# A change to a kernel

A Trainium2 kernel in raw Bass. Each change is traced through the code before it is run; then its result is given, and at the end why.

## The inputs

From the reference program:

~~~python
kernel_name = 'mk_conv_seq_d2_conv_nchw96_r2_b770cd'
~~~

The reference program's inputs, by name, type and shape:

~~~text
x: float32 [4, 48, 128, 128]
L0_conv_norm1_g: float32 [48]
L0_conv_norm1_b: float32 [48]
L0_conv_qkv_w: float32 [144, 48]
L0_conv_qkv_b: float32 [144]
L0_conv_rpb_table: float32 [225, 4]
L0_conv_proj_w: float32 [48, 48]
L0_conv_proj_b: float32 [48]
L0_conv_norm2_g: float32 [48]
L0_conv_norm2_b: float32 [48]
L0_conv_fc1_w: float32 [192, 48]
L0_conv_fc1_b: float32 [192]
L0_conv_fc2_w: float32 [48, 192]
L0_conv_fc2_b: float32 [48]
L0_conv_rel_idx: int32 [64, 64]
L1_conv_w1: float32 [288, 48]
L1_conv_g1: float32 [288]
L1_conv_b1: float32 [288]
L1_conv_m1: float32 [288]
L1_conv_v1: float32 [288]
L1_conv_wd: float32 [288, 1, 3, 3]
L1_conv_gd: float32 [288]
L1_conv_bd: float32 [288]
L1_conv_md: float32 [288]
L1_conv_vd: float32 [288]
L1_conv_w2: float32 [48, 288]
L1_conv_g2: float32 [48]
L1_conv_b2: float32 [48]
L1_conv_m2: float32 [48]
L1_conv_v2: float32 [48]
~~~

## The kernel

This version passes the check below. Parts that the changes do not touch are left out, as marked.

~~~python
from contextlib import ExitStack
import numpy as np
import concourse.bass as bass
from concourse import mybir
F32 = mybir.dt.float32
I32 = mybir.dt.int32
ALU = mybir.AluOpType
ACT = mybir.ActivationFunctionType
AX_X = mybir.AxisListType.X
P = 128
B, C, H, W = 4, 48, 128, 128
WS, NH = 8, 4
HD = C // NH
NT = WS * WS
EPS = 1e-5
ONE = 64
GW = 64
PAIRS = GW // (2 * WS)
TOK = PAIRS * 2 * NT
GROUPS = B * (H // WS) * (W // GW)
VB = 2 * 2 * HD
NB = 96
MID = 112
HID0 = 4 * C
HID1 = 288
PH, PW = 8, 8
PIN, POUT = (PH + 2) * (PW + 2), PH * PW
PC, PR = 8, 16
PATCHES = PC * PR
MROWS = 112
HALF = PC * PW
SC = HALF + 2
CH = 96
CHUNKS = HID1 // CH
TCH = 32
LOADS = CH // TCH
TAPROW = 32
HALVES = B * 2
STRIPS = GROUPS // 2
EXPANDS = PATCHES // 4
DEPTHS = CH // 4
def wait(eng, sem, n):
    if not isinstance(n, int) or n >= 1:
        eng.wait_ge(sem, n)
def bc(ap, axis, n):
    a = ap.unsqueeze(axis)
    shape = list(a.shape)
    shape[axis] = n
    return a.broadcast_to(shape)
def prepare_tables(nc, d, block, scratch, psum, kb, kb_set):
    ctx = ExitStack()
    sb = lambda n, s, t=F32: ctx.enter_context(nc.sbuf_tensor(n, s, t))
    sem = lambda n: ctx.enter_context(nc.semaphore(n))
    ids = sb("ids", [P, NT * NT], I32)
    table, number = sb("table", [P, 2, NH]), sb("number", [P, 2])
    taps = sb("taps", [P, HID1])
    gd, vd, md, bd = (sb(n, [TAPROW + 1, HID1]) for n in ("gd", "vd", "md", "bd"))
    sd, shift = sb("sd", [TAPROW + 1, HID1]), sb("shift", [TAPROW + 1, HID1])
    eps = sb("eps_d", [P, 1])
    size = [POUT * P, CH * POUT]
    places = scratch[:, 0:size[0]].rearrange("q (o i) -> q o i", o=POUT)
    onehot = scratch[:, size[0]:size[0] + 2 * NT * NT].rearrange("q (t n) -> q t n", t=2)
    idsf = scratch[:, size[0] + 2 * NT * NT:size[0] + 3 * NT * NT]
    bias = idsf[0:NH, :]
    mats = [scratch[:, size[0] + size[1] * k:size[0] + size[1] * (k + 1)].rearrange("q (c o) -> q c o", o=POUT)
            for k in range(2)]
    cleared, loaded, ids_loaded, cast = sem("t_cleared"), sem("t_loaded"), sem("ids_loaded"), sem("ids_cast")
    hot, looked_up, copied, stored, kb_loaded = (
        sem(n) for n in ("hot", "looked_up", "b_copied", "b_stored", "kb_loaded"))
    bn_loaded, table_loaded = sem("bn_loaded"), sem("table_loaded")
    root, scaled = sem("d_root"), sem("d_scaled")
    mat_ready, copied_v, copied_a = sem("mat_ready"), sem("mat_cv"), sem("mat_ca")
    mats_stored = [sem(f"mat_stored{k}") for k in range(2)]
    K = TAPROW + 1
    UNIT = 4
    NU = POUT // UNIT
    BLOCKS = NT * NT // 512
    @block.gpsimd
    def _(pool):
        for n, (t, value) in enumerate(((eps[:, :], EPS), (table[:, :, :], 0.0), (taps[:, :], 0.0),
                                       (places, 0.0))):
            nc.gpsimd.memset(t, value).then_inc(cleared, 1)
            pool.wait_ge(cleared, n + 1)
    @block.sync
    def _(sp):
        for dst, src in ((ids[:, :], d["rel_idx"].partition_broadcast(P)), (number[:, :], d["number"])):
            sp.dma_start(dst, src).then_inc(ids_loaded, 16)
        for t, n in ((vd, "vd"), (gd, "gd"), (md, "md"), (bd, "bd")):
            sp.dma_start(t[:, :], d[n].partition_broadcast(K)).then_inc(bn_loaded, 16)
        sp.wait_ge(cleared, 2)
        for t, rows in ((0, slice(0, P)), (1, slice(P, d["table"].shape[0]))):
            sp.dma_start(table[0:rows.stop - rows.start, t, :], d["table"][rows, :]).then_inc(table_loaded, 16)
        sp.wait_ge(cleared, 4)
        sp.dma_start(taps[0:9, :], d["wd"]).then_inc(loaded, 16)
        sp.dma_start(places[0:K, :, :], d["places"]).then_inc(loaded, 16)
        sp.wait_ge(copied, BLOCKS)
        sp.dma_start(d["rel_bias"], bias).then_inc(stored, 16)
        sp.wait_ge(stored, 16)
        sp.wait_ge(*kb_set)
        for s in range(2):
            for h in range(NH):
                src = d["rel_bias"][h].rearrange("(n m) -> n m", m=NT)
                sp.dma_start(kb[s][0:NT, :, h, :], bc(src, 1, 2 * PAIRS)).then_inc(kb_loaded, 16)
        for c in range(CHUNKS):
            sp.wait_ge(copied_v, NU // 2 * (c + 1))
            sp.wait_ge(copied_a, NU // 2 * (c + 1))
            for u in range(LOADS):
                sp.dma_start(d["conv_mats"][LOADS * c + u], mats[c % 2][0:MROWS, TCH * u:TCH * u + TCH, :])\
                    .then_inc(mats_stored[c % 2], 16)
    def mats_free(eng, c):
        if c == 1:
            eng.wait_ge(stored, 16)
        if c >= 2:
            eng.wait_ge(mats_stored[c % 2], 16 * LOADS * (c // 2))
    @block.vector
    def _(dve):
        dve.wait_ge(ids_loaded, 32)
        nc.vector.tensor_copy(idsf, ids[:, :]).then_inc(cast, 1)
        dve.wait_ge(cast, 1)
        for t in range(2):
            nc.vector.tensor_scalar(onehot[:, t, :], idsf, number[:, t:t + 1], None, ALU.is_equal).then_inc(hot, 1)
        dve.wait_ge(root, 1)
        nc.vector.reciprocal(vd[:, :], sd[:, :]).then_inc(scaled, 1)
        dve.wait_ge(scaled, 1)
        nc.vector.tensor_tensor(sd[:, :], vd[:, :], gd[:, :], ALU.mult).then_inc(scaled, 1)
        dve.wait_ge(scaled, 2)
        nc.vector.tensor_tensor(md[:, :], md[:, :], sd[:, :], ALU.mult).then_inc(scaled, 1)
        dve.wait_ge(loaded, 32)
        nc.vector.tensor_tensor(taps[0:9, :], taps[0:9, :], sd[0:9, :], ALU.mult).then_inc(scaled, 1)
        dve.wait_ge(scaled, 4)
        nc.vector.tensor_tensor(shift[:, :], bd[:, :], md[:, :], ALU.subtract).then_inc(scaled, 1)
        dve.wait_ge(scaled, 5)
        nc.vector.tensor_copy(taps[TAPROW:K, :], shift[0:1, :]).then_inc(scaled, 1)
        for j in range(0, BLOCKS, 2):
            dve.wait_ge(looked_up, j + 1)
            nc.vector.tensor_copy(bias[:, 512 * j:512 * j + 512], psum[0:NH, j, :]).then_inc(copied, 1)
        for c in range(CHUNKS):
            mats_free(dve, c)
            for u in range(NU * c, NU * (c + 1), 2):
                dve.wait_ge(mat_ready, u + 1)
                j = UNIT * (u % NU)
                nc.vector.tensor_copy(mats[c % 2][0:MROWS, :, j:j + UNIT].rearrange("q c o -> q o c"),
                                      psum[0:MROWS, u % 8, 0:UNIT * CH].rearrange("q (o c) -> q o c", c=CH)).then_inc(copied_v, 1)
    @block.scalar
    def _(act):
        act.wait_ge(bn_loaded, 64)
        act.wait_ge(cleared, 1)
        nc.scalar.activation(sd[:, :], vd[:, :], ACT.Sqrt, bias=eps[0:K, :]).then_inc(root, 1)
        for j in range(1, BLOCKS, 2):
            act.wait_ge(looked_up, j + 1)
            nc.scalar.activation(bias[:, 512 * j:512 * j + 512], psum[0:NH, j, :], ACT.Copy).then_inc(copied, 1)
        for c in range(CHUNKS):
            mats_free(act, c)
            for u in range(NU * c + 1, NU * (c + 1), 2):
                act.wait_ge(mat_ready, u + 1)
                j = UNIT * (u % NU)
                nc.scalar.activation(mats[c % 2][0:MROWS, :, j:j + UNIT].rearrange("q c o -> q o c"),
                                     psum[0:MROWS, u % 8, 0:UNIT * CH].rearrange("q (o c) -> q o c", c=CH), ACT.Copy)\
                    .then_inc(copied_a, 1)
    @block.tensor
    def _(pe):
        pe.wait_ge(table_loaded, 32)
        pe.wait_ge(hot, 2)
        for j in range(BLOCKS):
            for t in range(2):
                mm = nc.tensor.matmul(psum[0:NH, j, :], table[:, t, :], onehot[:, t, 512 * j:512 * j + 512],
                                      start=(t == 0), stop=(t == 1))
            mm.then_inc(looked_up, 1)
        pe.wait_ge(loaded, 32)
        pe.wait_ge(scaled, 6)
        pe.wait_ge(copied, BLOCKS)
        for u in range(CHUNKS * NU):
            if u >= 8:
                pe.wait_ge(copied_a if u % 2 else copied_v, (u - 8) // 2 + 1)
            c, j = u // NU, UNIT * (u % NU)
            for k in range(UNIT):
                mm = nc.tensor.matmul(psum[0:MROWS, u % 8, CH * k:CH * k + CH], places[:, j + k, 0:MROWS],
                                      taps[:, CH * c:CH * c + CH], start=True, stop=True)
            mm.then_inc(mat_ready, 1)
        pe.wait_ge(copied_a, NU // 2 * CHUNKS)
        pe.wait_ge(copied_v, NU // 2 * CHUNKS)
    return ctx, kb_loaded, mats_stored
def attention(nc, d):
    with ExitStack() as ctx:
        sb = lambda n, s, t=F32: ctx.enter_context(nc.sbuf_tensor(n, s, t))
        sem = lambda n: ctx.enter_context(nc.semaphore(n))
        ident = sb("ident", [P, P])
        headmask = sb("headmask", [P, NH])
        eps = sb("eps", [P, 1])
        w_qk = sb("w_qk", [P, 112])
        w_v, w_o = sb("w_v", [P, NB]), sb("w_o", [P, NB])
        qkv_w, qkv_b = sb("qkv_w", [C, 3 * C]), sb("qkv_b", [1, 3 * C])
        lnrow = sb("lnrow", [1, 3 * C])
        ln_g, ln_b = sb("ln_g", [C, 1]), sb("ln_b", [C, 1])
        xs = [sb(f"xs{s}", [C, TOK]) for s in range(2)]
        scratch = sb("scratch", [P, max(GROUPS * PAIRS * C, POUT * P + 2 * CH * POUT)])
        xtok = scratch[:, 0:GROUPS * PAIRS * C].rearrange("q (g p c) -> q g p c", g=GROUPS, p=PAIRS)
        sums, sq_sums, lnv, rstd = ([sb(f"{n}{s}", [P, PAIRS]) for s in range(2)] for n in ("sum", "sqs", "lnv", "rstd"))
        sums2, sq_sums2, lnv2, rstd2 = ([sb(f"{n}{s}", [P, PAIRS]) for s in range(2)] for n in ("sumb", "sqsb", "lnvb", "rstdb"))
        cen = [sb(f"cen{s}", [P, PAIRS, C]) for s in range(2)]
        cen2 = [sb(f"cenb{s}", [P, PAIRS, C]) for s in range(2)]
        sq, sq2 = sb("sq", [P, PAIRS, C]), sb("sqb", [P, PAIRS, C])
        xn = [sb(f"xn{s}", [P, PAIRS, C]) for s in range(2)]
        xnT = [sb(f"xnT{s}", [P, TOK]) for s in range(2)]
        qa = [sb(f"qa{s}", [P, TOK]) for s in range(2)]
        kb = [sb(f"kb{s}", [P, 2 * PAIRS, NH, NT]) for s in range(2)]
        vb = [sb(f"vb{s}", [P, 2 * PAIRS * VB]) for s in range(2)]
# ... lines 208 to 211 left out
        rden = [sb(f"rden{s}", [P, PAIRS * NH]) for s in range(2)]
        oT = sb("oT", [P, TOK])
        mid = [sb(f"mid{s}", [P, PAIRS, MID]) for s in range(2)]
        psum = ctx.enter_context(nc.psum_tensor("psum1", [P, 8, 512], F32))
        ps_s = psum[:, 0:2, :]
        ps_p = psum[:, 2:4, :]
        ps_x = psum[:, 4, :]
        ps_t = psum[0:64, 5, :]
        ps_o = psum[64:P, 5, :]
        ps_k = psum[:, 6, :]
        ps_y = psum[:, 7, :]
        w_loaded, fixed, w_bias, w_ready = sem("w_loaded"), sem("fixed"), sem("w_bias"), sem("w_ready")
        ident_put, lnrow_put = sem("ident_put"), sem("lnrow_put")
        x_loaded = [sem(f"x_loaded{s}") for s in range(2)]
        stored = [sem(f"mid_stored{s}") for s in range(2)]
        x_turned, x_copied, sum_done, cen_done, sq_done, var_done, ln_done, rstd_done, xn_done = (
            sem(n) for n in ("x_turned", "x_copied", "sum_done", "cen_done", "sq_done", "var_done", "ln_done",
                             "rstd_done", "xn_done"))
        xnT_ready, xnT_copied, qk_ready, q_copied, kb_done = (
            sem(n) for n in ("xnT_ready", "xnT_copied", "qk_ready", "q_copied", "kb_done"))
        v_ready, v_copied, s_ready, top_done, sub_done, exp_done = (
            sem(n) for n in ("v_ready", "v_copied", "s_ready", "top_done", "sub_done", "exp_done"))
        pT_ready, pT_copied, o_ready, den_done, rden_done, prob_done, oT_copied, y_ready, res_done = (
            sem(n) for n in ("pT_ready", "pT_copied", "o_ready", "den_done", "rden_done", "prob_done", "oT_copied",
                             "y_ready", "res_done"))
        sum2_done, cen2_done, sq2_done, var2_done, ln2_done, rstd2_done, mid_done = (
            sem(n) for n in ("sum2_done", "cen2_done", "sq2_done", "var2_done", "ln2_done", "rstd2_done", "mid_done"))
        HALF_G = PAIRS * NH // 2
        W_LOADS = 9
        W_FIXED, FIXED = 3, 18
        def has(g):
            return not isinstance(g, int) or 0 <= g < GROUPS
        def schedule(eng, step):
            for i in range(-4, 6):
                step(i, i % 2)
            with eng.Fori(6, GROUPS - 7, 2) as i:
                step(i, 0)
                step(i + 1, 1)
            for i in range(GROUPS - 6, GROUPS + 4):
                step(i, i % 2)
        block = ctx.enter_context(nc.Block(name="attention"))
        @block.gpsimd
        def _(pool):
            constants = [(t[...], 0.0) for t in (w_qk, w_v, w_o)]
            LOADED_INTO = len(constants)
            constants += [(t[...], 0.0) for t in (qa[0], qa[1], xnT[0], xnT[1], oT, vb[0], vb[1], kb[0], kb[1], mid[0], mid[1])]
            constants += [(eps[:, :], EPS)] + [(t[ONE:ONE + 1, :], 1.0) for t in (xnT[0], xnT[1], oT)]
            for n, (t, value) in enumerate(constants):
                nc.gpsimd.memset(t, value).then_inc(fixed, 1)
                pool.wait_ge(fixed, n + 1)
            assert (LOADED_INTO, len(constants)) == (W_FIXED, FIXED)
        @block.scalar
        def _(act):
            act.wait_ge(fixed, W_FIXED)
            for dst, src in ((ident[:, :], d["ident"]), (headmask[:, :], d["headmask"]), (qkv_w[:, :], d["qkv_wT"]),
                             (qkv_b[:, :], d["qkv_b"]), (ln_g[:, :], d["n1_g"]), (ln_b[:, :], d["n1_b"]),
                             (w_o[0:C // 2, 0:C], d["proj_wT"][0:C // 2, :]),
                             (w_o[32:32 + C // 2, 0:C], d["proj_wT"][C // 2:C, :]), (w_o[ONE:ONE + 1, 0:C], d["proj_b"])):
                act.dma_start(dst, src).then_inc(w_loaded, 16)
            for s in range(2):
                act.dma_start(xs[s][:, :], d["x_groups"][s]).then_inc(x_loaded[s], 16)
        @block.vector
        def _(dve):
            nc.vector.memset(ps_o, 0.0)
            dve.wait_ge(fixed, W_FIXED + 2)
            dve.wait_ge(w_loaded, 16 * W_LOADS)
            for s in range(2):
                last = nc.vector.tensor_copy(qa[s][0:NT, :].rearrange("q (n t) -> q n t", n=2 * PAIRS),
                                             bc(ident[0:NT, 0:NT], 1, 2 * PAIRS))
            last.then_inc(ident_put, 1)
            nc.vector.tensor_scalar(w_qk[0:C, 0:C], qkv_w[:, 0:C], ln_g[:, 0:1], HD ** -0.5, ALU.mult, ALU.mult)\
                .then_inc(w_ready, 1)
            nc.vector.tensor_scalar(w_qk[0:C, ONE:ONE + C], qkv_w[:, C:2 * C], ln_g[:, 0:1], None, ALU.mult)\
                .then_inc(w_ready, 1)
            nc.vector.tensor_scalar(w_v[0:C, 0:C], qkv_w[:, 2 * C:3 * C], ln_g[:, 0:1], None, ALU.mult)\
                .then_inc(w_ready, 1)
            dve.wait_ge(w_bias, 1)
            nc.vector.tensor_tensor(lnrow[:, :], ps_x[0:1, 0:3 * C], qkv_b[:, :], ALU.add).then_inc(lnrow_put, 1)
            dve.wait_ge(lnrow_put, 1)
            one = slice(ONE, ONE + 1)
            nc.vector.tensor_scalar(w_qk[one, 0:C], lnrow[:, 0:C], HD ** -0.5, None, ALU.mult).then_inc(w_ready, 1)
            nc.vector.tensor_copy(w_qk[one, ONE:ONE + C], lnrow[:, C:2 * C]).then_inc(w_ready, 1)
            nc.vector.tensor_copy(w_v[one, 0:C], lnrow[:, 2 * C:3 * C]).then_inc(w_ready, 1)
        @block.tensor
        def _(pe):
            pe.wait_ge(w_loaded, 16 * W_LOADS)
            nc.tensor.matmul(ps_x[0:1, 0:3 * C], ln_b[:, :], qkv_w[:, :], start=True, stop=True).then_inc(w_bias, 1)
        tables, kb_loaded, mats_stored = prepare_tables(nc, d, block, scratch, psum, kb, (fixed, FIXED))
        ctx.enter_context(tables)
        @block.sync
        def _(sp):
            def load(g, s):
                if has(g):
                    wait(sp, x_turned, g - 1)
                    sp.dma_start(xs[s][:, :], d["x_groups"][g]).then_inc(x_loaded[s], 16)
            def step(i, s):
                load(i + 6, s)
                if has(i - 4):
                    sp.wait_ge(mid_done, i - 3)
                    sp.dma_start(d["tok_mid"][i - 4], mid[s][:, :, :]).then_inc(stored[s], 16)
            schedule(sp, step)
            for s in range(2):
                sp.wait_ge(stored[s], 16 * (GROUPS // 2))
        @block.tensor
        def _(pe):
            pe.wait_ge(w_ready, 6)
            pe.wait_ge(ident_put, 1)
            pe.wait_ge(fixed, FIXED)
            pe.wait_ge(kb_loaded, 16 * 2 * NH)
            def step(i, s):
                if isinstance(i, int):
                    for sem, g in ((v_copied, i), (x_copied, i + 3), (res_done, i - 3), (oT_copied, i - 2)):
                        if has(g):
                            pe.wait_ge(sem, g + 1)
                if has(i):
                    pe.wait_ge(q_copied, i + 1)
                    pe.wait_ge(kb_done, i + 1)
                    wait(pe, sub_done, i)
                    for n in range(2 * PAIRS):
                        p, w = divmod(n, 2)
                        mm = nc.tensor.matmul(ps_s[NT * w:NT * w + NT, p // 2, 256 * (p % 2):256 * (p % 2) + 256],
                                              qa[s][:, NT * n:NT * n + NT], kb[s][:, n, :, :], start=True, stop=True)
                    mm.then_inc(s_ready, 1)
                if has(i + 1):
                    pe.wait_ge(xnT_copied, i + 2)
                if has(i + 2):
                    pe.wait_ge(xn_done, i + 3)
                if has(i + 1):
                    nc.tensor.matmul(ps_k[0:112, :], w_qk[:, :], xnT[1 - s][:, :], start=True, stop=True)\
                        .then_inc(qk_ready, 1)
                if has(i + 2):
                    for p in range(PAIRS):
                        mm = nc.tensor.transpose(ps_t[0:C, P * p:P * p + P], xn[s][:, p, :], ident[:, :])
                    mm.then_inc(xnT_ready, 1)
                if has(i + 4):
                    pe.wait_ge(x_loaded[s], 8 * (i + 4 - s) + 16)
                    if has(i):
                        pe.wait_ge(v_copied, i + 1)
                if has(i - 1):
                    wait(pe, pT_copied, 2 * i - 2)
                    for p in range(PAIRS):
                        if p % (PAIRS // 2) == 0:
                            pe.wait_ge(prob_done, 2 * i - 1 + p // (PAIRS // 2))
                        for h in range(2):
                            src = prob[1 - s][:, NH * p + 2 * h:NH * p + 2 * h + 2, :]
                            at = 256 * (p % 2) + P * h
                            mm = nc.tensor.transpose(ps_p[:, p // 2, at:at + P], src, ident[:, :])
                        if p % (PAIRS // 2) == 1:
                            mm.then_inc(pT_ready, 1)
                if has(i + 4):
                    for p in range(PAIRS):
                        mm = nc.tensor.transpose(ps_x[:, C * p:C * p + C], xs[s][:, P * p:P * p + P], ident[0:C, 0:C])
                    mm.then_inc(x_turned, 1)
                if has(i - 2):
                    pe.wait_ge(oT_copied, i - 1)
                    wait(pe, res_done, i - 2)
                    for p in range(PAIRS):
                        mm = nc.tensor.matmul(ps_y[:, C * p:C * p + NB], oT[:, P * p:P * p + P], w_o[:, :],
                                              start=True, stop=True)
                    mm.then_inc(y_ready, 1)
                if has(i - 1):
                    pe.wait_ge(pT_copied, 2 * i)
                    for p in range(PAIRS):
                        for w in range(2):
                            for h in range(2):
                                at = VB * (2 * p + h) + 2 * HD * w
                                tok = P * p + NT * w
                                mm = nc.tensor.matmul(ps_o[32 * h:32 * h + 2 * HD, tok:tok + NT], vb[1 - s][:, at:at + 2 * HD],
                                                      probT[:, p, h, NT * w:NT * w + NT], start=True, stop=True)
                    mm.then_inc(o_ready, 1)
                if has(i + 1):
                    if has(i + 4):
                        pe.wait_ge(x_copied, i + 5)
                    for p in range(PAIRS):
                        mm = nc.tensor.matmul(ps_x[:, C * p:C * p + NB], xnT[1 - s][:, P * p:P * p + P], w_v[:, :],
                                              start=True, stop=True)
                    mm.then_inc(v_ready, 1)
            schedule(pe, step)
        @block.vector
        def _(dve):
            def step(i, s):
                def total(k):
                    r = slice(HALF_G * k, HALF_G * (k + 1))
                    nc.vector.tensor_reduce(den[1 - s][:, r], prob[1 - s][:, r, :], AX_X, ALU.add).then_inc(den_done, 1)
                def inverse(k):
                    r = slice(HALF_G * k, HALF_G * (k + 1))
                    dve.wait_ge(den_done, 2 * i - 1 + k)
                    nc.vector.reciprocal(rden[1 - s][:, r], den[1 - s][:, r]).then_inc(rden_done, 1)
# ... lines 400 to 403 left out
                if has(i - 3):
                    dve.wait_ge(y_ready, i - 2)
                    wait(dve, stored[1 - s], 8 * (i - 3 - (1 - s)))
                    x = xtok[:, bass.ds(i - 3, 1), :, :].rearrange("q g p c -> q (g p) c")
                    nc.vector.tensor_tensor(m, ps_y[:, 0:PAIRS * C].rearrange("q (p c) -> q p c", c=C), x, ALU.add)\
                        .then_inc(res_done, 1)
                if has(i - 1):
                    inverse(0)
                    total(1)
                if has(i - 3):
                    dve.wait_ge(res_done, i - 2)
                    nc.vector.tensor_reduce(sums2[1 - s][:, :], m, AX_X, ALU.add).then_inc(sum2_done, 1)
                if has(i - 1):
                    inverse(1)
                if has(i + 3):
                    dve.wait_ge(x_copied, i + 4)
                    x = xtok[:, bass.ds(i + 3, 1), :, :].rearrange("q g p c -> q (g p) c")
                    nc.vector.tensor_reduce(sums[1 - s][:, :], x, AX_X, ALU.add).then_inc(sum_done, 1)
                if has(i - 3):
                    dve.wait_ge(sum2_done, i - 2)
                    nc.vector.scalar_tensor_tensor(cen2[1 - s][:, :, :], bc(sums2[1 - s][:, :], 2, C), -1.0 / C, m,
                                                   ALU.mult, ALU.add).then_inc(cen2_done, 1)
                sc = ps_s[:, :, :].rearrange("q b (h m) -> q (b h) m", m=NT)
                if has(i):
                    dve.wait_ge(s_ready, i + 1)
                    nc.vector.tensor_reduce(top[s][:, :], sc, AX_X, ALU.max).then_inc(top_done, 1)
                if has(i + 3):
                    dve.wait_ge(sum_done, i + 4)
                    x = xtok[:, bass.ds(i + 3, 1), :, :].rearrange("q g p c -> q (g p) c")
                    nc.vector.scalar_tensor_tensor(cen[1 - s][:, :, :], bc(sums[1 - s][:, :], 2, C), -1.0 / C, x,
                                                   ALU.mult, ALU.add).then_inc(cen_done, 1)
                if has(i):
                    dve.wait_ge(top_done, i + 1)
# ... lines 437 to 441 left out
                if has(i + 3):
                    dve.wait_ge(sq_done, i + 4)
                    nc.vector.tensor_reduce(sq_sums[1 - s][:, :], sq[:, :, :], AX_X, ALU.add).then_inc(var_done, 1)
                if has(i - 3):
                    dve.wait_ge(sq2_done, i - 2)
# ... lines 447 to 449 left out
        def _(act):
# ... lines 451 to 457 left out
            def step(i, s):
                if has(i + 1):
                    act.wait_ge(xnT_ready, i + 2)
                    nc.scalar.activation(xnT[1 - s][0:C, :], ps_t[0:C, :], ACT.Copy).then_inc(xnT_copied, 1)
                if has(i - 4):
                    act.wait_ge(var2_done, i - 3)
                    nc.scalar.activation(lnv2[s][:, :], sq_sums2[s][:, :], ACT.Ln, bias=eps[:, :], scale=1.0 / C)\
                        .then_inc(ln2_done, 1)
                if has(i):
                    act.wait_ge(v_ready, i + 1)
                    for h in range(2):
                        for w in range(2):
                            dst = vb[s][NT * h:NT * h + NT, :].rearrange(
                                "q (b w h e) -> q b w h e", w=2, h=2, e=HD)[:, :, w, h, :]
                            src = ps_x[NT * w:NT * w + NT, 0:PAIRS * C].rearrange("q (b h e) -> q b h e", h=2, e=HD)
                            last = nc.scalar.activation(dst, src[:, :, h, :], ACT.Copy)
                    last.then_inc(v_copied, 1)
                if has(i - 4):
                    act.wait_ge(ln2_done, i - 3)
                    nc.scalar.activation(rstd2[s][:, :], lnv2[s][:, :], ACT.Exp, scale=-0.5).then_inc(rstd2_done, 1)
                if has(i - 2):
                    act.wait_ge(o_ready, i - 1)
                    nc.scalar.activation(oT[0:32 + 2 * HD, :], ps_o[0:32 + 2 * HD, :], ACT.Copy).then_inc(oT_copied, 1)
                if has(i + 1):
                    act.wait_ge(qk_ready, i + 2)
                    keys(i, s, range(0, 3))
                if has(i - 1):
                    for k in range(2):
                        act.wait_ge(pT_ready, 2 * i - 1 + k)
                        nc.scalar.activation(probT[:, 2 * k:2 * k + 2, :, :].rearrange("q p h n -> q (p h n)"),
                                             ps_p[:, k, :], ACT.Copy).then_inc(pT_copied, 1)
                if has(i + 4):
                    if isinstance(i, int) and i == 5:
                        act.wait_ge(mats_stored[0], 16 * LOADS * 2)
                        act.wait_ge(mats_stored[1], 16 * LOADS)
                    act.wait_ge(x_turned, i + 5)
                    x = xtok[:, bass.ds(i + 4, 1), :, :].rearrange("q g p c -> q (g p c)")
                    nc.scalar.activation(x, ps_x[:, 0:PAIRS * C], ACT.Copy).then_inc(x_copied, 1)
                if has(i + 1):
                    keys(i, s, range(3, NH)).then_inc(kb_done, 1)
                if has(i):
                    act.wait_ge(sub_done, i + 1)
                    nc.scalar.activation(prob[s][:, :, :], prob[s][:, :, :], ACT.Exp).then_inc(exp_done, 1)
                if has(i + 3):
                    act.wait_ge(var_done, i + 4)
                    nc.scalar.activation(lnv[1 - s][:, :], sq_sums[1 - s][:, :], ACT.Ln, bias=eps[:, :], scale=1.0 / C)\
                        .then_inc(ln_done, 1)
                    act.wait_ge(ln_done, i + 4)
                    nc.scalar.activation(rstd[1 - s][:, :], lnv[1 - s][:, :], ACT.Exp, scale=-0.5).then_inc(rstd_done, 1)
            schedule(act, step)
        @block.gpsimd
        def _(pool):
            def step(i, s):
                if has(i - 1):
                    for k in range(2):
                        r = slice(HALF_G * k, HALF_G * (k + 1))
                        pool.wait_ge(rden_done, 2 * i - 1 + k)
                        nc.gpsimd.tensor_tensor(prob[1 - s][:, r, :], prob[1 - s][:, r, :], bc(rden[1 - s][:, r], 2, NT),
                                                ALU.mult).then_inc(prob_done, 1)
                if has(i - 4):
                    pool.wait_ge(rstd2_done, i - 3)
                    nc.gpsimd.tensor_tensor(mid[s][:, :, 0:C], cen2[s][:, :, :], bc(rstd2[s][:, :], 2, C),
                                            ALU.mult).then_inc(mid_done, 1)
                if has(i - 3):
                    pool.wait_ge(cen2_done, i - 2)
                    nc.gpsimd.tensor_tensor(sq2[:, :, :], cen2[1 - s][:, :, :], cen2[1 - s][:, :, :], ALU.mult)\
                        .then_inc(sq2_done, 1)
                if has(i + 3):
                    pool.wait_ge(cen_done, i + 4)
                    nc.gpsimd.tensor_tensor(sq[:, :, :], cen[1 - s][:, :, :], cen[1 - s][:, :, :], ALU.mult).then_inc(sq_done, 1)
                    pool.wait_ge(rstd_done, i + 4)
                    nc.gpsimd.tensor_tensor(xn[1 - s][:, :, :], cen[1 - s][:, :, :], bc(rstd[1 - s][:, :], 2, C), ALU.mult)\
                        .then_inc(xn_done, 1)
            schedule(pool, step)
def mlp(nc, d, block, room, psum, stored, emptied):
    REST = HID0 - P
    with ExitStack() as ctx:
        used = [0]
        def sb(name, shape):
            size = int(np.prod(shape[1:]))
            at, used[0] = used[0], used[0] + size
            t = room[0:shape[0], at:at + size]
            if len(shape) == 2:
                return t
            axes = "abc"[:len(shape) - 1]
            return t.rearrange(f"q ({' '.join(axes)}) -> q {' '.join(axes)}", **dict(zip(axes, shape[1:])))
        sem = lambda n: ctx.enter_context(nc.semaphore(n))
        ident = sb("ident2", [P, P])
# ... lines 546 to 562 left out
        turned, ln_copied, x_copied, hid_ready, y_ready = (
            sem(n) for n in ("m_turned", "m_ln_copied", "m_x_copied", "m_hid_ready", "m_y_ready"))
        def has(j):
            return not isinstance(j, int) or 0 <= j < STRIPS
        def schedule(eng, step):
            for j in range(-1, 4):
                step(j, j % 2)
# ... lines 570 to 575 left out
        def _(sp):
            for s in range(2):
                sp.dma_start(mid[s][:, :, :, :].rearrange("q k p e -> q k (p e)"), d["mid_strips"][s])\
                    .then_inc(loaded[s], 16)
            sp.wait_ge(fixed, 1)
            for dst, src in ((ident[:, :], d["ident"]), (fc1[:, :], d["fc1_wT"]), (g[:, :], d["n2_g"]), (b[:, :], d["n2_b"]),
                             (w2[:, 0:C], d["fc2_wT"][0:P, :]), (w2r[0][0:REST, 0:C], d["fc2_wT"][P:HID0, :]),
                             (w2r[1][REST:P, 0:C], d["fc2_wT"][P:HID0, :]), (b1[:, :], d["fc1_b"][0:P, :]),
                             (b1r[0:REST, :], d["fc1_b"][P:HID0, :]), (b1r[REST:P, :], d["fc1_b"][P:HID0, :]),
                             (b2c[0:C, :], d["fc2_b"]), (b2c[ONE:ONE + C, :], d["fc2_b"])):
                sp.dma_start(dst, src).then_inc(w_loaded, 16)
            def load(j, s):
                if has(j):
                    wait(sp, turned, j - 1)
                    sp.dma_start(mid[s][:, :, :, :].rearrange("q k p e -> q k (p e)"),
                                 d["mid_strips"][j]).then_inc(loaded[s], 16)
            def step(j, s):
                load(j + 3, 1 - s)
                if has(j - 1):
                    sp.wait_ge(y_done, j)
                    for k in range(2):
                        x0 = (GW + 1) * k
                        sp.dma_start(d["img_strips"][:, j - 1, :, x0:x0 + GW + 1], y[1 - s][64 * k:64 * k + C, :, k:k + GW + 1])\
                            .then_inc(stored[1 - s], 16)
            schedule(sp, step)
        @block.tensor
        def _(pe):
            pe.wait_ge(w_loaded, 16 * 12)
            nc.tensor.matmul(ps_y[0:1, 0, 0:HID0], b[:, :], fc1[:, :], start=True, stop=True).then_inc(w_bias, 1)
            pe.wait_ge(w_ready, 3)
            def step(j, s):
                if has(j + 1):
                    pe.wait_ge(loaded[1 - s], 8 * (j + 1 - (1 - s)) + 16)
                    wait(pe, ln_copied, j + 1)
                    wait(pe, x_copied, j + 1)
                    for k in range(2):
                        for p in range(PAIRS):
                            mm = nc.tensor.transpose(ps_t[0:MID, k, P * p:P * p + P], mid[1 - s][:, k, p, :], ident[:, :])
                    mm.then_inc(turned, 1)
                if has(j - 1):
                    pe.wait_ge(gelu_done, 3 * j)
                    wait(pe, y_done, j - 2)
                    for half in range(2):
                        for k in range(2):
                            mm = nc.tensor.matmul(ps_y[64 * k:64 * k + 64, 1 - s, :], w2r[k][:, :] if half else w2[:, :],
                                                  hid[1 - s][:, 2 if half else k, :], start=(half == 0), stop=(half == 1))
                    mm.then_inc(y_ready, 1)
                if has(j):
                    pe.wait_ge(ln_copied, j + 1)
                    for k in range(2):
                        wait(pe, gelu_done, 3 * j - 2 + k)
                        nc.tensor.matmul(ps_h[:, k, :], w1[:, 0:P], lnT[s][:, k, :], start=True, stop=True)\
                            .then_inc(hid_ready, 1)
                    wait(pe, gelu_done, 3 * j)
                    for k in range(2):
                        mm = nc.tensor.matmul(ps_h[REST * k:REST * k + REST, 2, :], w1[:, P:HID0], lnT[s][:, k, :],
                                              start=True, stop=True)
                    mm.then_inc(hid_ready, 1)
            schedule(pe, step)
        @block.vector
        def _(dve):
            for t in (w1, w2, w2r[0], w2r[1]):
                nc.vector.memset(t[...], 0.0)
            nc.vector.memset(b2c[:, :], 0.0).then_inc(fixed, 1)
            for t in (lnT[0], lnT[1], xT[0], xT[1], y[0], y[1]):
                last = nc.vector.memset(t[...], 0.0)
            last.then_inc(w_ready, 1)
            dve.wait_ge(w_ready, 1)
            for s in range(2):
                nc.vector.memset(lnT[s][ONE:ONE + 1, :, :], 1.0)
            dve.wait_ge(w_loaded, 16 * 12)
            dve.wait_ge(w_bias, 1)
            nc.vector.tensor_copy(bias_row[:, :], ps_y[0:1, 0, 0:HID0]).then_inc(w_ready, 1)
            nc.vector.tensor_scalar(w1[0:C, :], fc1[:, :], g[:, 0:1], None, ALU.mult)
            dve.wait_ge(w_ready, 2)
            nc.vector.tensor_copy(w1[ONE:ONE + 1, :], bias_row[:, :]).then_inc(w_ready, 1)
            def step(j, s):
                if has(j - 1):
                    dve.wait_ge(x_copied, j)
                    dve.wait_ge(y_ready, j)
                    wait(dve, stored[1 - s], 16 * (j - 1 - (1 - s)))
                    px = lambda ap: ap.rearrange("q (n r c) -> q n r c", r=WS, c=WS)
                    nc.vector.tensor_tensor(y[1 - s][:, :, 1:GW + 1].rearrange("q r (n c) -> q n r c", c=WS),
                                            px(ps_y[:, 1 - s, :]), px(xT[1 - s][:, :]), ALU.add).then_inc(y_done, 1)
                if has(j + 1):
                    wait(dve, y_done, j)
                    dve.wait_ge(turned, j + 2)
                    for k in range(2):
                        r = slice(64 * k, 64 * k + C)
                        last = nc.vector.tensor_scalar(xT[1 - s][r, :], ps_t[ONE:ONE + C, k, :], b2c[r, 0:1], None, ALU.add)
                    last.then_inc(x_copied, 1)
            schedule(dve, step)
        @block.scalar
        def _(act):
            act.wait_ge(w_ready, 3)
            def step(j, s):
                if has(j + 1):
                    act.wait_ge(turned, j + 2)
                    nc.scalar.activation(lnT[1 - s][0:C, :, :].rearrange("q k t -> q (k t)"),
                                         ps_t[0:C, :, :].rearrange("q k t -> q (k t)"), ACT.Copy).then_inc(ln_copied, 1)
                if has(j):
                    for k in range(3):
                        act.wait_ge(hid_ready, 3 * j + k + 1)
                        nc.scalar.activation(hid[s][:, k, :], ps_h[:, k, :], ACT.Gelu,
                                             bias=(b1r if k == 2 else b1)[:, 0:1]).then_inc(gelu_done, 1)
            schedule(act, step)
def conv(nc, d):
    with ExitStack() as ctx:
        sb = lambda n, s: ctx.enter_context(nc.sbuf_tensor(n, s, F32))
        sem = lambda n: ctx.enter_context(nc.semaphore(n))
        ident = sb("ident3", [P, P])
# ... lines 687 to 691 left out
        SLOTS = 5
        SIDE = HALF // 2 + 2
        BIAS = (C, ONE + C)
        PART = 4
# ... lines 696 to 705 left out
        psum = ctx.enter_context(nc.psum_tensor("psum2", [P, 8, 512], F32))
# ... lines 707 to 717 left out
        STEPS = [(pc, a, PART) for pc in range(PC // 2) for a in range(0, PR, PART)]
        NSTEP = len(STEPS)
        def schedule(eng, first, chunk):
            first()
            with eng.Fori(0, HALVES // 2 - 1, 1) as b:
# ... lines 723 to 728 left out
        CUT = CHUNKS - 2
        def more(b, hx):
            return not (hx == 1 and isinstance(b, int))
        FIXED = 2 + 5 + 2 + SLOTS + 1 + LOADS + 2 + 2 * SLOTS
        slot_of = [0] + [1 + j % (SLOTS - 2) for j in range(1, PR - 1)] + [SLOTS - 1]
        PER_HALF = [slot_of.count(s) for s in range(SLOTS)]
# ... lines 735 to 759 left out
        def cut_piece(copy, j):
# ... lines 761 to 764 left out
            copy(dst, src).then_inc(cut, 1)
        def close_borders(eng, memset, hx, h):
            def ones(r):
                at = ONE * r + 32
                return xp[at:at + 32, :, :].rearrange("k (c j) (r x) -> k c j r x", j=PR, x=PW + 2)
            eng.wait_ge(cut, PR * (h + 1))
            if hx == 0:
                last = memset(ones(0)[:, 0, :, :, 0], 0.0)
            else:
                last = memset(ones(1)[:, PC // 2 - 1, :, :, PW + 1], 0.0)
            last.then_inc(border_set, 1)
            eng.wait_ge(border_set, 2 * h + 1)
            for r in range(2):
                memset(ones(r)[:, :, 0, 0, :], 0.0)
# ... lines 779 to 784 left out
        def _(pool):
            constants = [(t[...], 0.0) for t in (w1, w2, *c2.values(), *h2T, *piece, xp)]
            constants += [(t[96:P, :, :], 0.0) for t in mats]
            constants += [(h1[96:P, :, :], 1.0), (eps[:, :], EPS)]
            constants += [(t[at:at + 32, :, :], 1.0) for t in piece for at in (32, ONE + 32)]
            assert len(constants) == FIXED
            for n, (t, value) in enumerate(constants):
                nc.gpsimd.memset(t, value).then_inc(fixed, 1)
                pool.wait_ge(fixed, n + 1)
            loads = [(ident[:, :], d["ident"]), (w1[0:C, :, :], d["w1T"]), (w1[ONE:ONE + C, :, :], d["w1T"])]
            loads += [(e[n], d[f"bn1_{n}"].partition_broadcast(P)) for n in "gbmv"]
            loads += [(w2[0:CH, k, 0:C], d["w2T"][CH * k:CH * k + CH, :]) for k in range(CHUNKS)]
            loads += [(q[n][:, :], d[f"bn2_{n}"].partition_broadcast(CH)) for n in "gv"]
            loads += [(c2[n][r:r + C, :], d[f"bn2_{n}"].rearrange("(c a) -> c a", a=1)) for n in "gbmv" for r in (0, ONE)]
            assert len(loads) == 20
            for dst, src in loads:
                pool.dma_start(dst, src).then_inc(w_loaded, 16)
            nc.gpsimd.memset(y[:, :, :], 0.0).then_inc(y_stored, 32)
            pool.wait_ge(y_stored, 32)
            for s in range(2):
                pool.wait_ge(img_stored[s], 32 * (H // WS // 2))
            for j in range(PR):
                slot, nth = place_of(j)
                wait(pool, cut, nth)
                lo, hi, off = piece_rows(j)
                for r in range(2):
                    pool.dma_start(piece[slot][ONE * r:ONE * r + C, off:off + hi - lo, :],
                                   d["img_images"][:, 0, lo:hi, HALF // 2 * r:HALF // 2 * r + SIDE]).then_inc(first_loaded, 16)
                pool.wait_ge(first_loaded, 32 * (j + 1))
                cut_piece(nc.gpsimd.tensor_copy, j)
            close_borders(pool, nc.gpsimd.memset, 0, 0)
        mlp(nc, d, block, room, psum, img_stored, (mlp_gelu, mlp_done))
        @block.sync
        def _(sp):
# ... lines 819 to 823 left out
            def load_half(b, hx, h):
                for j in range(PR):
                    slot, nth = place_of(j)
                    wait(sp, cut, PR * h + nth)
                    lo, hi, off = piece_rows(j)
                    for r in range(2):
# ... lines 830 to 832 left out
            def chunk(b, hx, c, last):
                k = number(b, hx, c)
                if not last:
                    for s in range(LOADS):
                        sp.wait_ge(unit_ready, 2 * before_depthwise(k) + DEPTHS // LOADS * (s + 1))
                        sp.dma_start(mats[s][0:MROWS, :, :], d["conv_mats"][LOADS * ((c + 1) % CHUNKS) + s])\
                            .then_inc(mats_loaded[s], 16)
# ... lines 840 to 849 left out
        def _(pe):
            pe.wait_ge(w_ready, 5)
            def bank_free(before, j):
                wait(pe, unit_dve if j % 2 else unit_act, before + (j - 4) // 2 + 1)
            def emptied(before):
                pe.wait_ge(unit_act, before)
# ... lines 856 to 867 left out
            def depthwise(k):
                for j in range(0, DEPTHS, 2):
                    if j % (DEPTHS // LOADS) == 0:
                        pe.wait_ge(mats_loaded[j // (DEPTHS // LOADS)], 16 * (k + 1))
                    for u in range(2):
                        bank_free(before_depthwise(k), j + u)
# ... lines 874 to 916 left out
        def _(act):
            act.wait_ge(w_loaded, 16 * 20)
            nc.scalar.activation(e["t"], e["v"], ACT.Sqrt, bias=eps[:, :]).then_inc(root, 1)
            nc.scalar.activation(q["t"][:, :], q["v"][:, :], ACT.Sqrt, bias=eps[0:CH, :]).then_inc(root, 1)
            nc.scalar.activation(c2["t"][:, :], c2["v"][:, :], ACT.Sqrt, bias=eps[:, :]).then_inc(root, 1)
            def units(before, expand):
                for j in range(0, EXPANDS if expand else DEPTHS, 2):
                    act.wait_ge(unit_ready, 2 * before + j + 1)
                    evacuate(True, j, expand).then_inc(unit_act, 1)
            def chunk(b, hx, c, last):
                k = number(b, hx, c)
                units(before_depthwise(k), False)
                if not last:
                    units(before_expand(k + 1), True)
                for n in range(NSTEP):
                    m = STEPS[n][2]
                    act.wait_ge(turned, NSTEP * k + n + 1)
                    nc.scalar.activation(h2T[n % 2][0:CH, :, :].rearrange("q r t -> q (r t)"), ps_t[n % 2][0:CH, :],
                                         ACT.Copy).then_inc(copied, 1)
            def first():
                units(0, True)
                for s in range(2):
                    act.wait_ge(img_stored[s], 32 * (STRIPS // 2))
            schedule(act, first, chunk)
# ... lines 941 to 1023 left out
def tap_places():
    places = np.zeros((TAPROW + 1, POUT, P), np.float32)
    for r in range(PH):
        for c in range(PW):
# ... lines 1028 to 1031 left out
def head_mask():
    mask = np.zeros((P, NH), np.float32)
    for h in range(NH):
        mask[ONE + HD * h:ONE + HD * (h + 1), h] = 1
    return mask
def kernel(**inputs):
    from concourse.bacc import Bacc
    from concourse.bass_utils import run_bass_kernel_spmd
    L0 = lambda n: np.asarray(inputs["L0_conv_" + n])
    L1 = lambda n: np.asarray(inputs["L1_conv_" + n])
    x = np.asarray(inputs["x"])
    groups = x.reshape(B, C, H // WS, WS, W // GW, GW // WS, WS).transpose(0, 2, 4, 1, 5, 3, 6)
    arrays = {
        "x_groups": groups.reshape(GROUPS, C, TOK),
        "n1_g": L0("norm1_g").reshape(C, 1), "n1_b": L0("norm1_b").reshape(C, 1),
        "qkv_wT": L0("qkv_w").T, "qkv_b": L0("qkv_b").reshape(1, 3 * C),
        "table": L0("rpb_table"), "rel_idx": L0("rel_idx").reshape(NT * NT),
        "proj_wT": L0("proj_w").T, "proj_b": L0("proj_b").reshape(1, C),
        "n2_g": L0("norm2_g").reshape(C, 1), "n2_b": L0("norm2_b").reshape(C, 1),
        "fc1_wT": L0("fc1_w").T, "fc1_b": L0("fc1_b").reshape(HID0, 1),
        "fc2_wT": L0("fc2_w").T, "fc2_b": L0("fc2_b").reshape(C, 1),
        "w1T": L1("w1").T, "wd": L1("wd").reshape(HID1, 9).T, "w2T": L1("w2").T,
        "ident": np.eye(P, dtype=np.float32), "headmask": head_mask(), "places": tap_places(),
        "number": np.arange(2 * P, dtype=np.float32).reshape(2, P).T,
    }
    for k, bn in (("1", "bn1"), ("2", "bn2")):
# ... lines 1058 to 1063 left out
    d = {n[3:]: nc.dram_tensor(n, a.shape, mybir.dt.from_np(a.dtype), kind="ExternalInput").ap() for n, a in arrays.items()}
    halves = (B, W // HALF, 2, C, H, HALF // 2)
    for n, shape in (("conv_mats", (HID1 // TCH, MROWS, TCH, POUT)), ("rel_bias", (NH, NT * NT)),
                     ("tok_mid", (GROUPS, P, PAIRS * MID)), ("img_mid", (C, B * H, W + 2))):
        d[n] = nc.dram_tensor(n, shape, F32, kind="Internal").ap()
    d["out"] = nc.dram_tensor("out", (B * 4, C, H * HALF // 2), F32, kind="ExternalOutput").ap()
    block_program(nc, d)
    got = run_bass_kernel_spmd(nc, [arrays], core_ids=[0]).results[0]["out"]
    return got.reshape(halves).transpose(0, 3, 4, 1, 2, 5).reshape(B, C, H, W)
~~~

## The check

Each version is built for the chip and then run in the instruction-level simulator with its race detector on. The run must end, and the outputs must be finite and agree with the reference within bounds. A version can fail by a data race, a semaphore race, a deadlock, NaN or inf, wrong values, a read of memory that it has not written, or a refusal by the build. The simulator fills memory that was never written with NaN and refuses most reads of bytes that still belong to an earlier tile.

## Change 1, to the kernel above

~~~diff
--- before.py
+++ after.py
@@ -58,6 +58,7 @@
     sd, shift = sb("sd", [TAPROW + 1, HID1]), sb("shift", [TAPROW + 1, HID1])
     eps = sb("eps_d", [P, 1])
     size = [POUT * P, CH * POUT]
+    scratch = scratch[:, scratch.shape[1] - size[0] - 2 * size[1]:]
     places = scratch[:, 0:size[0]].rearrange("q (o i) -> q o i", o=POUT)
     onehot = scratch[:, size[0]:size[0] + 2 * NT * NT].rearrange("q (t n) -> q t n", t=2)
     idsf = scratch[:, size[0] + 2 * NT * NT:size[0] + 3 * NT * NT]
@@ -192,7 +193,6 @@
         qkv_w, qkv_b = sb("qkv_w", [C, 3 * C]), sb("qkv_b", [1, 3 * C])
         lnrow = sb("lnrow", [1, 3 * C])
         ln_g, ln_b = sb("ln_g", [C, 1]), sb("ln_b", [C, 1])
-        xs = [sb(f"xs{s}", [C, TOK]) for s in range(2)]
         scratch = sb("scratch", [P, max(GROUPS * PAIRS * C, POUT * P + 2 * CH * POUT)])
         xtok = scratch[:, 0:GROUPS * PAIRS * C].rearrange("q (g p c) -> q g p c", g=GROUPS, p=PAIRS)
         sums, sq_sums, lnv, rstd = ([sb(f"{n}{s}", [P, PAIRS]) for s in range(2)] for n in ("sum", "sqs", "lnv", "rstd"))
@@ -222,10 +222,10 @@
         ps_y = psum[:, 7, :]
         w_loaded, fixed, w_bias, w_ready = sem("w_loaded"), sem("fixed"), sem("w_bias"), sem("w_ready")
         ident_put, lnrow_put = sem("ident_put"), sem("lnrow_put")
-        x_loaded = [sem(f"x_loaded{s}") for s in range(2)]
+        x_loaded = sem("x_loaded")
         stored = [sem(f"mid_stored{s}") for s in range(2)]
-        x_turned, x_copied, sum_done, cen_done, sq_done, var_done, ln_done, rstd_done, xn_done = (
-            sem(n) for n in ("x_turned", "x_copied", "sum_done", "cen_done", "sq_done", "var_done", "ln_done",
+        sum_done, cen_done, sq_done, var_done, ln_done, rstd_done, xn_done = (
+            sem(n) for n in ("sum_done", "cen_done", "sq_done", "var_done", "ln_done",
                              "rstd_done", "xn_done"))
         xnT_ready, xnT_copied, qk_ready, q_copied, kb_done = (
             sem(n) for n in ("xnT_ready", "xnT_copied", "qk_ready", "q_copied", "kb_done"))
@@ -238,6 +238,13 @@
             sem(n) for n in ("sum2_done", "cen2_done", "sq2_done", "var2_done", "ln2_done", "rstd2_done", "mid_done"))
         HALF_G = PAIRS * NH // 2
         W_LOADS = 9
+        FREE = (GROUPS * PAIRS * C - POUT * P - 2 * CH * POUT) // (PAIRS * C)
+        X_PARTS = [0, 4, FREE, FREE + 35, FREE + 70, GROUPS]
+        def load_x(eng, part):
+            groups = slice(X_PARTS[part], X_PARTS[part + 1])
+            eng.dma_start(xtok[:, groups, :, :], d["x_tokens"][:, groups, :, :]).then_inc(x_loaded, 16)
+        def x_here(eng, g):
+            eng.wait_ge(x_loaded, 16 * next(n for n in range(1, len(X_PARTS)) if g < X_PARTS[n]))
         W_FIXED, FIXED = 3, 18
         def has(g):
             return not isinstance(g, int) or 0 <= g < GROUPS
@@ -268,8 +275,8 @@
                              (w_o[0:C // 2, 0:C], d["proj_wT"][0:C // 2, :]),
                              (w_o[32:32 + C // 2, 0:C], d["proj_wT"][C // 2:C, :]), (w_o[ONE:ONE + 1, 0:C], d["proj_b"])):
                 act.dma_start(dst, src).then_inc(w_loaded, 16)
-            for s in range(2):
-                act.dma_start(xs[s][:, :], d["x_groups"][s]).then_inc(x_loaded[s], 16)
+            for part in range(2):
+                load_x(act, part)
         @block.vector
         def _(dve):
             nc.vector.memset(ps_o, 0.0)
@@ -300,12 +307,12 @@
         ctx.enter_context(tables)
         @block.sync
         def _(sp):
-            def load(g, s):
-                if has(g):
-                    wait(sp, x_turned, g - 1)
-                    sp.dma_start(xs[s][:, :], d["x_groups"][g]).then_inc(x_loaded[s], 16)
+            sp.wait_ge(mats_stored[0], 16 * LOADS * 2)
+            sp.wait_ge(mats_stored[1], 16 * LOADS)
+            sp.wait_ge(x_loaded, 32)
+            for part in range(2, len(X_PARTS) - 1):
+                load_x(sp, part)
             def step(i, s):
-                load(i + 6, s)
                 if has(i - 4):
                     sp.wait_ge(mid_done, i - 3)
                     sp.dma_start(d["tok_mid"][i - 4], mid[s][:, :, :]).then_inc(stored[s], 16)
@@ -320,7 +327,7 @@
             pe.wait_ge(kb_loaded, 16 * 2 * NH)
             def step(i, s):
                 if isinstance(i, int):
-                    for sem, g in ((v_copied, i), (x_copied, i + 3), (res_done, i - 3), (oT_copied, i - 2)):
+                    for sem, g in ((v_copied, i), (res_done, i - 3), (oT_copied, i - 2)):
                         if has(g):
                             pe.wait_ge(sem, g + 1)
                 if has(i):
@@ -343,10 +350,6 @@
                     for p in range(PAIRS):
                         mm = nc.tensor.transpose(ps_t[0:C, P * p:P * p + P], xn[s][:, p, :], ident[:, :])
                     mm.then_inc(xnT_ready, 1)
-                if has(i + 4):
-                    pe.wait_ge(x_loaded[s], 8 * (i + 4 - s) + 16)
-                    if has(i):
-                        pe.wait_ge(v_copied, i + 1)
                 if has(i - 1):
                     wait(pe, pT_copied, 2 * i - 2)
                     for p in range(PAIRS):
@@ -358,10 +361,6 @@
                             mm = nc.tensor.transpose(ps_p[:, p // 2, at:at + P], src, ident[:, :])
                         if p % (PAIRS // 2) == 1:
                             mm.then_inc(pT_ready, 1)
-                if has(i + 4):
-                    for p in range(PAIRS):
-                        mm = nc.tensor.transpose(ps_x[:, C * p:C * p + C], xs[s][:, P * p:P * p + P], ident[0:C, 0:C])
-                    mm.then_inc(x_turned, 1)
                 if has(i - 2):
                     pe.wait_ge(oT_copied, i - 1)
                     wait(pe, res_done, i - 2)
@@ -380,8 +379,8 @@
                                                       probT[:, p, h, NT * w:NT * w + NT], start=True, stop=True)
                     mm.then_inc(o_ready, 1)
                 if has(i + 1):
-                    if has(i + 4):
-                        pe.wait_ge(x_copied, i + 5)
+                    if has(i):
+                        pe.wait_ge(v_copied, i + 1)
                     for p in range(PAIRS):
                         mm = nc.tensor.matmul(ps_x[:, C * p:C * p + NB], xnT[1 - s][:, P * p:P * p + P], w_v[:, :],
                                               start=True, stop=True)
@@ -416,7 +415,8 @@
                 if has(i - 1):
                     inverse(1)
                 if has(i + 3):
-                    dve.wait_ge(x_copied, i + 4)
+                    if isinstance(i, int):
+                        x_here(dve, i + 3 if i < 5 else GROUPS - 1)
                     x = xtok[:, bass.ds(i + 3, 1), :, :].rearrange("q g p c -> q (g p) c")
                     nc.vector.tensor_reduce(sums[1 - s][:, :], x, AX_X, ALU.add).then_inc(sum_done, 1)
                 if has(i - 3):
@@ -486,13 +486,6 @@
                         act.wait_ge(pT_ready, 2 * i - 1 + k)
                         nc.scalar.activation(probT[:, 2 * k:2 * k + 2, :, :].rearrange("q p h n -> q (p h n)"),
                                              ps_p[:, k, :], ACT.Copy).then_inc(pT_copied, 1)
-                if has(i + 4):
-                    if isinstance(i, int) and i == 5:
-                        act.wait_ge(mats_stored[0], 16 * LOADS * 2)
-                        act.wait_ge(mats_stored[1], 16 * LOADS)
-                    act.wait_ge(x_turned, i + 5)
-                    x = xtok[:, bass.ds(i + 4, 1), :, :].rearrange("q g p c -> q (g p c)")
-                    nc.scalar.activation(x, ps_x[:, 0:PAIRS * C], ACT.Copy).then_inc(x_copied, 1)
                 if has(i + 1):
                     keys(i, s, range(3, NH)).then_inc(kb_done, 1)
                 if has(i):
@@ -1042,7 +1035,7 @@
     x = np.asarray(inputs["x"])
     groups = x.reshape(B, C, H // WS, WS, W // GW, GW // WS, WS).transpose(0, 2, 4, 1, 5, 3, 6)
     arrays = {
-        "x_groups": groups.reshape(GROUPS, C, TOK),
+        "x_tokens": groups.reshape(GROUPS, C, PAIRS, P).transpose(3, 0, 2, 1),
         "n1_g": L0("norm1_g").reshape(C, 1), "n1_b": L0("norm1_b").reshape(C, 1),
         "qkv_wT": L0("qkv_w").T, "qkv_b": L0("qkv_b").reshape(1, 3 * C),
         "table": L0("rpb_table"), "rel_idx": L0("rel_idx").reshape(NT * NT),
~~~

### Trace

1. Hunks in order.
 - prepare_tables: `scratch` is rebound to its last size[0]+2*size[1] columns.
 - attention: the `xs` buffers go.
 - `x_loaded` becomes one semaphore; `x_turned` and `x_copied` go.
 - New names: `FREE`, `X_PARTS`, `load_x`, `x_here`.
 - Activation queue: loads parts 0 and 1 into `xtok`.
 - SP: three waits, then parts 2 to 4; the per-step load goes.
 - PE: both `x_copied` waits, the `x_loaded` wait and the x transposes into `ps_x` go; a `v_copied` wait now stands before the V matmul.
 - DVE: `x_here` replaces the `x_copied` wait.
 - ACT: the copy into `xtok`, with its `mats_stored` waits, goes.
 - Host: `x_tokens` replaces `x_groups`.

2. Sizes. GROUPS = 4*16*2 = 128, PAIRS = 4, C = 48, so one group takes 192 floats and `xtok` 24576. The tables need 8192 + 2*6144 = 20480. The rebound table area starts at float 4096. FREE = 4096 // 192 = 21, so X_PARTS = [0, 4, 21, 56, 91, 128]. Parts 0 and 1 end at float 4032, below 4096. `onehot` is 8192..16384 and `idsf` 16384..20480 within the area; the two `mats` end at 20480. All fit, and the early parts overlap no table. SBUF use only shrinks.

3. Layout. `groups.reshape(GROUPS, C, PAIRS, P).transpose(3, 0, 2, 1)` gives [token, group, pair, channel]. The old transpose of `xs[s][:, P * p:P * p + P]` put token on the partition and channel at C*p, which is the same element. The DMA steps partitions in dim 0 only. The lines that place the arrays in DRAM are partly left out.

4. Can parts 2 to 4 overwrite tables in use? SP waits `mats_stored[0]` at 96 (c = 0 and 2, three loads each) and `mats_stored[1]` at 48. These are the full totals. Each store followed `copied_v` and `copied_a`, which followed the matmuls reading `places`. `onehot`, `idsf` and `bias` are finished earlier, since SP waits `stored` at 16 before the matrix stores. So the region is free when part 2 starts. Nor is this a cycle: none of these waits depends on a pipeline step.

5. PE and `ps_x`. V of group i+1 is written in step i after `pe.wait_ge(v_copied, i + 1)`, and ACT copies group i in its own step i, from `v_ready` raised in PE step i-1. No cycle. At i = -1 nothing needs freeing, and `w_ready` at 6 follows DVE's read of `ps_x` for `lnrow`. In step 127 no V is written; the integer wait at the head of each tail step still covers `vb` for the output matmul.

6. Did the removed `x_copied` wait also protect `cen`? DVE in step i writes cen of group i+3 into the slot that Pool read for xn of group i+1. In step i-1 DVE waits `sq_done` at i+3, raised by Pool's square of group i+2, which Pool issues after xn of group i+1. Each Q7 core takes its instructions in order, and a completion needs all eight cores, so the later completion covers the earlier instruction. At i = -1: cen[0] for group 2 follows `sq_done` 2, after xn of group 0. Covered.

7. `xn` reuse: Pool writes group i+3 after `rstd_done` i+4. ACT raised that in step i, whose first line waits `xnT_ready` i+2, the transposes of group i+1. That closes the slot. `sq_sums` and `rstd`: `sq_done` i+4 comes after Pool's own earlier wait on `rstd_done` i+2 and its xn for group i+1, so both slots are free.

8. `kb`, `vb`, `oT` and `probT` are written after `qk_ready`, `v_ready`, `o_ready` and `pT_ready`, each raised by PE after its last read of the slot's earlier occupant. Lines 437 to 441 and 451 to 457, with the q copy and `keys`, are left out.

9. The new reads of `xtok`. At i = -3 DVE calls `x_here(dve, 0)`. Since 0 < 4, n = 1 and it waits `x_loaded` >= 16. Groups 0 to 3 (i = -3..0) use 16; groups 4 to 7 (i = 1..4) use 32; from i = 5 the count is 80.

10. Are 32 and 80 unambiguous? SP issues part 2 only after `sp.wait_ge(x_loaded, 32)`, so 32 can be met only by parts 0 and 1 together. 80 is all five. Inside the Fori no wait is needed after 80.

11. Is 16 unambiguous? `for part in range(2): load_x(act, part)` issues both DMAs with no wait between, each adding 16 to the same semaphore. Part 1 is in flight beside part 0. The Trainium skill's DMA page says that completion on one issuing queue is not FIFO, and that two DMAs in flight sharing a semaphore let a wait for the first pass on increments of the second. So 16 can be made of part 1's increments while part 0 has not landed.

12. Does another DVE wait order part 0 before i = -3? DVE earlier waits `fixed`, `w_loaded`, `w_bias`, `lnrow_put`, `ids_loaded`, `cast`, `root`, `scaled`, `loaded`, `looked_up`, `stored`, `mat_ready` and `mats_stored`. None follows an x DMA's completion: `w_loaded` counts only the nine earlier loads. SP's wait at 32 raises nothing for DVE before that read. In time the table work is long, so both parts have probably landed and values would be right; yet no line makes the order. In the other printed DMA waits, any DMA on the semaphore that the wait does not count is issued only after the counted ones have completed or after the wait.

13. Weighing: data layout, table reuse and slot reuse hold. The remaining fault is the wait at 16 that either of two concurrent DMAs can help to meet. It is an ordering fault independent of timing, so the race detector is expected to report it as a semaphore race; the data read behind it is the same fault seen later. The doubt is whether the detector takes DMAs of one queue as ordered. The forecast is a semaphore race on `x_loaded`.

Verdict before the run: it fails with a semaphore race (chance of passing: 33 in 100).

### Result

The version failed with a semaphore race.

~~~text
SemaphoreRace: DVE (I-1498) waits for semaphore $106 x_loaded >= 16, which can be met by Activation (I-99) (incremented it to 16) and also by Activation (I-100) (incremented it to 32): on hardware the wait may pass after either.
~~~

## Trying a fix

Step 11 found this: DVE's wait for 16 on `x_loaded` is the message's wait, and Activation's I-99 and I-100 are parts 0 and 1. The repair must stop counting one of two concurrent loads on one semaphore; starting `x_here` at n = 2 counts both and leaves them overlapping.

~~~diff
--- before.py
+++ after.py
@@ -245,5 +245,5 @@
             eng.dma_start(xtok[:, groups, :, :], d["x_tokens"][:, groups, :, :]).then_inc(x_loaded, 16)
         def x_here(eng, g):
-            eng.wait_ge(x_loaded, 16 * next(n for n in range(1, len(X_PARTS)) if g < X_PARTS[n]))
+            eng.wait_ge(x_loaded, 16 * next(n for n in range(2, len(X_PARTS)) if g < X_PARTS[n]))
         W_FIXED, FIXED = 3, 18
         def has(g):
~~~

DVE now waits for 32 for groups 0 to 7 and for 80 from group 8. Only parts 0 and 1 can make 32, because SP issues part 2 after its own wait for 32; 80 counts all five. No wait joins a cycle and no space changes. The remaining risk is a buffer order that the removed `x_copied` wait gave, such as reuse of `cen`, which now rests on Pool's order. Chance of passing: 82 in 100.

The patched version passed the check.

The run confirms that counting both early loads satisfies the detector; the patched version was not run on a chip. The patch cures the fault but adds more order than needed: groups 0 to 3 now wait for part 1 too, so DVE can no longer start on part 0 alone, and the boundary 4 in `X_PARTS` no longer changes any wait. The two loads still overlap. Separate semaphores for parts 0 and 1, with each wait that needs both parts waiting on both, would let groups 0 to 3 wait for part 0 alone.

## Why change 1 failed

The deciding rule is in the message (a wait that two unordered increments can meet) and in the Trainium skill's DMA page: two DMAs in flight on one semaphore can fill each other's count.

On a chip the order is not guaranteed, and a read of groups 0 to 3 could be stale by that page. The table work before the read makes this improbable; not run.

The kernel before the change kept one semaphore per slot, `x_loaded[s]`, and reloaded a slot only after a wait on `x_turned`.

The trace in hindsight. The forecast before change 1 was right, and step 11 decided it. The message settles the doubt in step 13: for a wait on a semaphore that both raise, the detector does not take the increments of two DMAs of one queue, issued with no wait between, as ordered.

Steps 2, 9 and 10 hold: their sizes and the waits for 32 and 80 stand unchanged in the patched version.

Step 8 leaned on lines left out (437 to 441, 451 to 457), and step 3 on the partly hidden DRAM placement. The patched version keeps both and passes, so nothing fails there in that run. Step 12's guess that the data has probably landed is not run.

To carry over. When several DMAs issued without a wait between them are put on one semaphore, check each wait on it for a value below the total in flight; raise such a wait to that total, give each DMA its own semaphore, or order the uncounted DMA after the wait or after the completions that the wait counts, as one queue does not order completions.
